# A change to a kernel

A Trainium2 kernel in raw Bass. Each change is traced through the code before it is run; then its result is given, and at the end why.

## The inputs

From the reference program:

~~~python
kernel_name = 'mk_decoder_postln_d1_seqx_r8_6158b8'
~~~

The reference program's inputs, by name, type and shape:

~~~text
x: float32 [32, 64, 128]
ctx_1024: float32 [32, 64, 128]
L0_attn_in_proj_w: float32 [384, 128]
L0_attn_in_proj_b: float32 [384]
L0_attn_out_proj_w: float32 [128, 128]
L0_attn_out_proj_b: float32 [128]
L0_xattn_Wq: float32 [128, 128]
L0_xattn_bq: float32 [128]
L0_xattn_Wk: float32 [128, 128]
L0_xattn_bk: float32 [128]
L0_xattn_Wv: float32 [128, 128]
L0_xattn_bv: float32 [128]
L0_xattn_Wo: float32 [128, 128]
L0_xattn_bo: float32 [128]
L0_ffn_sW1: float32 [1, 128, 512]
L0_ffn_sb1: float32 [1, 512]
L0_ffn_sW2: float32 [1, 512, 128]
L0_ffn_sb2: float32 [1, 128]
L0_ffn_rW1: float32 [15, 128, 256]
L0_ffn_rb1: float32 [15, 256]
L0_ffn_rW2: float32 [15, 256, 128]
L0_ffn_rb2: float32 [15, 128]
L0_ffn_gW: float32 [128, 15]
L0_ffn_gb: float32 [15]
~~~

## The kernel

This version passes the check below. Parts that the changes do not touch are left out, as marked.

~~~python
from contextlib import ExitStack
import concourse.bass as bass
from concourse import mybir
F32 = mybir.dt.float32
I32 = mybir.dt.int32
BF16 = mybir.dt.bfloat16
ALU = mybir.AluOpType
ACT = mybir.ActivationFunctionType
AX_X = mybir.AxisListType.X
P = 128
E = 128
S, B = 32, 64
T = S * B
NG = T // P
NC = 4
# ... lines 16 to 19 left out
EPS = 1e-5
W_Q, W_K, W_V, W_O, X_Q, X_K, X_V, X_O = (i * E for i in range(8))
C_ID = 0
# ... lines 23 to 32 left out
NE = 15
FE = 256
NX = NE + 2
TOPK = 3
EW = FE + 2 * E + 2
ROOM = T + P
NT = (TOPK * T + NE * (P - 1)) // P
# ... lines 40 to 61 stand in the diff
        def sem(name):
            return ctx.enter_context(nc.semaphore(name))
        psum = ctx.enter_context(nc.psum_tensor("psum", [P, 8 * 512], F32))
        bank = [psum[:, 512 * i:512 * i + 512] for i in range(8)]
# ... lines 66 to 98 left out
        expert_w = sb("expert_w", [P, NX, EW])
# ... lines 100 to 117 stand in the diff
        run_over = sb("run_over", [P, RUNS + 2])
# ... lines 119 to 128 stand in the diff
        probs_turned = turned_room[:, 0:1024].rearrange("p (a b) -> p a b", a=2)
        head_out = turned_room[:, 1024:1024 + 2 * P].rearrange("p (a b) -> p a b", a=2)
        q_heads_room = q_heads[:, :, :, :].rearrange("p a b c -> p (a b c)")
        k_heads_room = k_heads[:, :, :, :].rearrange("p a b c -> p (a b c)")
        v_blocks_room = v_blocks[:, :, :].rearrange("p b e -> p (b e)")
        x2_pre = x1_pre
        bn3 = probs[:, 2, 0:NG * 6].rearrange("p (g a) -> p g a", g=NG)
        mean_var3 = probs[:, 2, NG * 6:NG * 8].rearrange("p (g a) -> p g a", g=NG)
        rstd3 = probs[:, 2, NG * 8:NG * 9]
        nmean3 = probs[:, 2, NG * 9:NG * 10]
        var_eps3 = probs[:, 2, NG * 10:NG * 11]
        newton3 = probs[:, 2, NG * 11:NG * 12]
        selected = probs[:, 0, 0:4 * TOPK * NE].rearrange("p (a b) -> p a b", b=NE)
        one_hot = probs[:, 0, 256:256 + 4 * TOPK * NE].rearrange("p (g k e) -> p g k e", g=4, k=TOPK)
        gates = probs[:, 1, 0:NG * (NE + 1)].rearrange("p (g e) -> p g e", g=NG)
        ctx_room = expert_w[:, 0:6, 0:512]
        ctx_row, kT, v_turned = ctx_room[:, 0:2, :], ctx_room[:, 2:4, :], ctx_room[:, 4:6, :]
        x1T_room = xT
        x1T_out = x1T_room.rearrange("p (o l c t n) -> p c n l t o", o=OCT, l=4, c=NC, t=16, n=2)
        q_heads2 = q_heads_room.rearrange("p (a b h) -> p a b h", a=2, h=4)
        probs2 = k_heads_room[:, 0:3072].rearrange("p (a b) -> p a b", a=3)
# ... lines 150 to 160 stand in the diff
        b2_blocks = v_pairs_room[:, 0:8 * E].rearrange("p (h a) -> p h a", h=2)
        routed_y = [q_heads_room[:, 0:2048].rearrange("p (g e) -> p g e", e=E),
# ... lines 163 to 166 left out
        h_shared = [xT[:, :].rearrange("p (a b c) -> p a b c", a=2, b=2),
# ... lines 168 to 175 stand in the diff
        o += 4 * P
        y_tile = k_heads_room[:, o:o + NB * E].rearrange("p (a b) -> p a b", a=NB)
        ident = consts[:, C_ID:C_ID + P]
# ... lines 179 to 213 left out
        s_head_psum = sem("s_head_psum")
# ... lines 215 to 221 left out
        s_small = sem("s_small")
        s_b2 = sem("s_b2")
        s_router_ready = sem("s_router_ready")
# ... lines 225 to 230 left out
        s_chosen = sem("s_chosen")
# ... lines 232 to 246 stand in the diff
        s_staged = sem("s_staged")
# ... lines 248 to 259 stand in the diff
        s_gatesT = sem("s_gatesT")
        s_acc = sem("s_acc")
# ... lines 262 to 264 left out
        s_ln3 = sem("s_ln3")
        s_rstd3 = sem("s_rstd3")
        s_final = sem("s_final")
        s_final_v = sem("s_final_v")
# ... lines 269 to 301 left out
        s_x2 = sem("s_x2")
        block = ctx.enter_context(nc.Block(no_gpsimd_drain=True))
        SP = mybir.EngineType.SP
        SCALE1 = float(D) ** -0.5
        SCALE2 = float(E) ** -0.5
        CTX_EARLY = 5
# ... lines 308 to 324 stand in the diff
            return stage[:, t % NS, :]
        def shared_bank(k, a):
            return bank[2 * (k % 2) + a]
        def store(queue, c, i):
            dst = out.rearrange("(j c n) (h b) e -> c (n h) b j e", j=PAIRS, c=NC, h=2)[c, i, :, :, :]
            queue.dma_start(dst, acc[:, 4 * c + i, :]).then_inc(s_out, 16)
        @block.sync
        def _(sp):
# ... lines 333 to 357 left out
            sp.dma_start(x_rows[:, :, :], x_n).then_inc(s_x_rows, 16)
# ... lines 359 to 362 left out
            v_by_batch(2)
# ... lines 364 to 370 stand in the diff
            for c in range(NC):
# ... lines 372 to 376 left out
            for c in range(NC):
                for h in range(2):
                    sp.dma_start(x1[:, 4 * c + h:4 * c + 4:2, :],
                                 x1_scr.rearrange("(h q x) e -> h q x e", h=2, q=P)[h][:, 2 * c:2 * c + 2, :]
                                 ).then_inc(s_x1_loaded[c], 16)
            sp.wait_ge(s_k_heads2, OCT)
            sp.wait_ge(s_v_pairs, OCT)
# ... lines 384 to 449 stand in the diff
        def _(pe):
# ... lines 451 to 677 left out
            def shared_out(c, j):
                if j == 0:
# ... lines 680 to 683 left out
                    if c == 1:
                        pe.wait_ge(s_acc, 1)
# ... lines 686 to 692 stand in the diff
# ... lines 693 to 882 left out
            def tile_turned(t):
# ... lines 884 to 890 stand in the diff
# ... lines 891 to 896 left out
            def tile_out(t):
                pe.wait_ge(s_h_tile, t + 1)
                if t >= 2:
                    pe.wait_ge(s_y_tile, t - 1)
                for a in range(2):
                    mm = pe.matmul(bank[6 + t % 2][:, 0:E], h_tile[:, t % 2, a, :],
# ... lines 903 to 909 stand in the diff
                    tile_turned(i)
                if 1 <= i < NT + 1:
                    tile_in(i - 1)
                if i == 2:
                    pe.wait_ge(s_acc, 2)
# ... lines 915 to 920 left out
        def _(act):
# ... lines 922 to 939 left out
            def k_masked(c):
# ... lines 941 to 943 left out
                for h in range(4):
                    a = act.activation(k_heads[:, c % 2, h, :], bank[1][:, :], ACT.Identity, bias=bias_k_masked[:, h:h + 1],
                                       scale=m_h4[:, h:h + 1])
                a.then_inc(s_k_heads, 1)
            def exps(g):
                act.wait_ge(s_shifted, g + 1)
                if g >= 3:
                    act.wait_ge(s_probs_turned, g - 2)
                act.activation(probs[:, g % 3, :], bank[2 + g % 2][:, :], ACT.Exp, scale=SCALE1).then_inc(s_exps, 1)
            def u_out(g):
                act.wait_ge(s_head_psum, g + 1)
# ... lines 955 to 1024 left out
            def x2T_out(c):
                act.wait_ge(s_x2_turned, c + 1)
                act.copy(x2T[:, 512 * c:512 * c + 512], bank[CHAIN_BANK[c]]).then_inc(s_x2T, 1)
            def x2_apply(c):
                act.wait_ge(s_nmean2, c + 1)
                for j in range(4):
                    act.activation(x2[:, 4 * c + j, :], x2_pre[:, c % 2, j, :], ACT.Identity, bias=nmean2[:, c % 2, j:j + 1],
                                   scale=rstd2[:, c % 2, j:j + 1]).then_inc(s_x2, 1)
# ... lines 1033 to 1042 stand in the diff
                    act.wait_ge(s_cross_proj, c - 1)
                act.copy(o_rowsT[:, c % 2, :], bank[CHAIN_BANK[c]]).then_inc(s_o_rowsT, 1)
            def gates_out(h):
                act.wait_ge(s_gates_turned, h + 1)
                act.copy(gatesT[:, h, :], bank[7][:, P * h:P * h + P]).then_inc(s_gatesT, 1)
# ... lines 1048 to 1084 left out
            u_out(5)
            exps(9)
            exps(10)
            k_masked(3)
            exps(11)
            u_out(6)
            u_out(7)
            exps(12)
# ... lines 1093 to 1105 left out
            u_out(15)
            x1T_by_octet(2)
            x1T_by_octet(3)
            k_masked2(2)
            q_masked_first(slice(0, 2))
            q_masked_first(slice(2, 8))
            v_apart(2)
            exps2(0)
# ... lines 1114 to 1130 left out
            x2_apply(0)
# ... lines 1132 to 1138 stand in the diff
            exp_logits(0)
# ... lines 1140 to 1155 left out
            exps2(15)
# ... lines 1157 to 1163 stand in the diff
            u2_out(15)
# ... lines 1165 to 1167 left out
            shared_gelu(1)
# ... lines 1169 to 1177 stand in the diff
            shared_gelu(4)
# ... lines 1179 to 1182 left out
            def applied3(first, count, half):
                act.wait_ge(s_nmean3, half)
                for g in range(first, first + count):
# ... lines 1186 to 1192 stand in the diff
                    t = i
# ... lines 1194 to 1196 left out
                    for a in range(2):
                        ins = act.activation(h_tile[:, t % 2, a, :], bank[2 + t % 2][:, P * a:P * a + P], ACT.Gelu,
                                             bias=tile_weights(t)[:, EW - 2 + a:EW - 1 + a])
                    ins.then_inc(s_h_tile, 1)
                if i >= 1:
# ... lines 1202 to 1217 stand in the diff
            dve.memset(ones[:, :], 1.0).then_inc(s_ones, 1)
# ... lines 1219 to 1221 left out
            dve.tensor_tensor(bias_k_masked[:, :], m_h4, bias_cols[:, 1:2].broadcast_to([P, 4]), ALU.mult).then_inc(s_prep, 1)
            dve.memset(mean_var2[:, :, :, 2:3], EPS)
            dve.memset(more_sum[:, 0, :], 0.0)
            dve.memset(totals[:, 1, :], 1.0)
            dve.memset(run_over[:, 0:1], 1.0)
# ... lines 1227 to 1233 stand in the diff
                dve.wait_ge(s_first_proj, 2)
                for h in range(4):
                    ins = dve.tensor_scalar(k_heads[:, 0, h, 0:P], bank[5][:, 0:P], m_h4[:, h:h + 1], bias_k_masked[:, h:h + 1],
                                            ALU.mult, ALU.add)
                ins.then_inc(s_k_start, 1)
# ... lines 1239 to 1390 left out
            def routed(ins):
                step[0] += 1
                ins.then_inc(s_routed, 1)
                dve.wait_ge(s_routed, step[0])
            def route_top(c):
# ... lines 1396 to 1416 left out
                dve.tensor_tensor(route_exp[:, :, :], route_in[:, :, 0:NE + TOPK],
                                  route_in[:, :, NE:NE + 1].broadcast_to([P, 4, NE + TOPK]), ALU.subtract).then_inc(s_logits_shifted, 1)
            def route_slots(c):
                dve.wait_ge(s_ranks, c + 1)
                dve.tensor_tensor(selected[:, :, :].rearrange("p (g k) e -> p g k e", k=TOPK), one_hot[:, :, :, :],
                                  bank[CHAIN_BANK[c]][:, 0:64].rearrange("p (g e) -> p g e", e=16)[:, :, 0:NE]
                                  .unsqueeze(2).broadcast_to([P, 4, TOPK, NE]), ALU.mult).then_inc(s_selected, 1)
                dve.wait_ge(s_selected, c + 1)
                with nc.allow_low_precision(reason="whole numbers below 2**24"):
# ... lines 1426 to 1449 stand in the diff
                                         in0=x2[:, 4 * c:4 * c + 4, :], scalar=2.0,
                                         in1=bank[SHARED_BANK[c]].rearrange("p (g e) -> p g e", e=E),
                                         op0=ALU.mult, op1=ALU.add).then_inc(s_acc, 1)
# ... lines 1453 to 1597 left out
# ... lines 1598 to 1609 stand in the diff
            flat = totals[:, 2:NL, :].rearrange("p c e -> p (c e)")
            routed(dve.tensor_tensor(by_level, flat.unsqueeze(2).broadcast_to([P, NC * NE, NJ]),
# ... lines 1612 to 1614 left out
            for c in range(NL):
                ins = dve.tensor_tensor(by_expert[:, c, :, :], totals[:, c, :].unsqueeze(1).broadcast_to([P, NE, NE]),
# ... lines 1617 to 1626 stand in the diff
            routed(dve.tensor_tensor(totals[:, :, :], totals[:, :, :], run_end[:, :, :], ALU.subtract))
# ... lines 1628 to 1631 left out
            routed(dve.tensor_tensor(run_data[:, :, :], run_data[:, :, :],
                                     run_over[:, 0:RUNS + 1].unsqueeze(1).broadcast_to([P, 2, RUNS + 1]), ALU.mult))
# ... lines 1634 to 1640 stand in the diff
            def expert_staged(t, expert_of):
                if t % 4 == 0:
                    expert_of = nc.values_load_multi_w_load_instructions(
                        tile_of(t, 1), engines=[mybir.EngineType.DVE], min_val=0, max_val=NE,
                        skip_runtime_bounds_check_because="the table counts the experts that end before the tile")[1]
                if t >= NS:
                    dve.wait_ge(s_tile_out, t - NS + 1)
# ... lines 1648 to 1659 stand in the diff
                    dve.wait_ge(s_tile_psum, t - 1)
# ... lines 1661 to 1686 stand in the diff
                    ins = dve.bn_stats(bn3[:, 4 * c + j, :], acc[:, 4 * c + j, :])
                ins.then_inc(s_y_sum, 1)
                dve.wait_ge(s_y_sum, 4 * c + TOPK + 1)
                for j in range(4):
                    ins = dve.bn_aggr(mean_var3[:, 4 * c + j, :], bn3[:, 4 * c + j, :])
# ... lines 1692 to 1700 stand in the diff
                routed(dve.tensor_scalar(rstd3[:, gs].bitcast(I32), var_eps3[:, gs].bitcast(I32), 1, None, ALU.logical_shift_right))
                routed(dve.tensor_scalar(rstd3[:, gs].bitcast(I32), rstd3[:, gs].bitcast(I32), -1.0, float(0x5f3759df),
                                         ALU.mult, ALU.add))
            def root_newton(c0, c1):
                gs = slice(4 * c0, 4 * c1)
                routed(dve.scalar_tensor_tensor(out=newton3[:, gs], in0=var_eps3[:, gs], scalar=-0.5, in1=rstd3[:, gs],
                                                op0=ALU.mult, op1=ALU.mult))
                routed(dve.tensor_tensor(newton3[:, gs], newton3[:, gs], rstd3[:, gs], ALU.mult))
                routed(dve.scalar_tensor_tensor(out=rstd3[:, gs], in0=newton3[:, gs], scalar=1.5, in1=rstd3[:, gs],
                                                op0=ALU.add, op1=ALU.mult))
            def sum_mean(c0, c1):
                gs = slice(4 * c0, 4 * c1)
                dve.scalar_tensor_tensor(out=nmean3[:, gs], in0=mean_var3[:, gs, 0], scalar=-1.0,
                                         in1=rstd3[:, gs], op0=ALU.mult, op1=ALU.mult).then_inc(s_nmean3, 1)
            def sum_applied(first, count, root):
                dve.wait_ge(s_nmean3, root)
                for g in range(first, first + count):
                    dve.tensor_scalar(acc[:, g, :], acc[:, g, :], rstd3[:, g:g + 1], nmean3[:, g:g + 1],
                                      ALU.mult, ALU.add).then_inc(s_final_v, 1)
# ... lines 1720 to 1723 left out
            for t in range(NT):
                xinT_out(t)
                if t == 3:
# ... lines 1727 to 1759 stand in the diff
            sum_applied(4 * (NC - 1), 2, 3)
        @block.gpsimd
        def _(pool):
            pool.memset(v_blocks[:, B // 4:B, :].rearrange("p b e -> p (b e)"), 0.0).then_inc(s_v_zero, 1)
            pool.memset(minus_half[:, :], -0.5)
            def x_biased(c):
                if c == 0:
                    pool.wait_ge(s_x_rows, 16)
                    pool.wait_ge(s_bias_rows, 16)
                pool.tensor_tensor(x_rows[:, 4 * c:4 * c + 4, :], x_rows[:, 4 * c:4 * c + 4, :],
                                   bias_rows[:, R_BO:R_BO + E].unsqueeze(1).broadcast_to([P, 4, E]), ALU.add).then_inc(s_x_biased, 1)
            def normalise(g):
                pool.wait_ge(s_inv_sums, 2 * (g + 1))
                pool.tensor_tensor(probs[:, g % 3, :].rearrange("p (a t) -> p a t", t=S),
                                   probs[:, g % 3, :].rearrange("p (a t) -> p a t", t=S),
                                   inv_sums[:, g % 2, :].unsqueeze(2).broadcast_to([P, 16, S]), ALU.mult).then_inc(s_probs, 1)
# ... lines 1776 to 1785 left out
            def x1_biased(c):
                pool.wait_ge(s_x1_loaded[c], 32)
                pool.tensor_tensor(x1[:, 4 * c:4 * c + 4, :], x1[:, 4 * c:4 * c + 4, :],
                                   bias_rows[:, R_XO:R_XO + E].unsqueeze(1).broadcast_to([P, 4, E]), ALU.add).then_inc(s_x1_biased, 1)
# ... lines 1790 to 1792 left out
            def scatter(first, count):
                for n in range(first, first + count):
# ... lines 1795 to 1806 stand in the diff
# ... lines 1807 to 1854 left out
# ... lines 1855 to 1870 stand in the diff
        return np.asarray(inputs[name])
# ... lines 1872 to 1891 left out
        axis=1).astype(np.float32)
# ... lines 1893 to 1905 left out
    a["g_b"] = f("L0_ffn_gb")
# ... lines 1907 to 1914 stand in the diff
# ... lines 1915 to 1924 left out
~~~

## The check

Each version is built for the chip and then run in the instruction-level simulator with its race detector on. The run must end, and the outputs must be finite and agree with the reference within bounds. A version can fail by a data race, a semaphore race, a deadlock, NaN or inf, wrong values, a read of memory that it has not written, or a refusal by the build. The simulator fills memory that was never written with NaN and refuses most reads of bytes that still belong to an earlier tile.

## Change 1, to the kernel above

~~~diff
--- before.py
+++ after.py
@@ -40,22 +40,21 @@
 TABLE = NT + -NT % 4
 NL = NC + 2
 RUNS = NL * NE
-DONE_BY = tuple((4 * P * TOPK * (c + 1) + NE * (P - 1)) // P for c in range(NC))
 SOON = (NC - 1) * 4 * TOPK
 NB = 8
+NY = 4
 NS = 5
-XW = E + 2
-ROWS = NE * ROOM + P
+ROWS = NE * ROOM + TABLE * P
 K_IOTA, K_BASE, K_T, K_TP, K_J = 0, NE, 2 * NE, 2 * NE + TABLE, 2 * NE + 2 * TABLE
 K_L = K_J + T // P
 K_FIRST = K_L + NE * NE
 K_RUN = K_FIRST + NE
 K_END = K_RUN + RUNS + 1
-def build(nc, x_t, x_n, ctx_k, ctx_v, w_pack, c_pack, b_row, e_w, e_b2, g_w, g_b, k_row, dst_rows, out):
+def build(nc, x_t, x_n, ctx_k, ctx_v, w_pack, c_pack, b_row, e_w, e_b2, g_w, g_b, k_row, out):
     v_scr = nc.dram_tensor("v_scr", [T, E], F32).ap()
     x1_scr = nc.dram_tensor("x1_scr", [T, E], F32).ap()
-    x_srt = nc.dram_tensor("x_srt", [ROWS, XW], F32).ap()
-    y_tok = nc.dram_tensor("y_tok", [NT * P + TOPK * T, E], F32).ap()
+    x_srt = nc.dram_tensor("x_srt", [ROWS, E], F32).ap()
+    y_srt = nc.dram_tensor("y_srt", [ROWS, E], F32).ap()
     with ExitStack() as ctx:
         def sb(name, shape, dt=F32):
             return ctx.enter_context(nc.sbuf_tensor(name, shape, dt))
@@ -100,18 +99,15 @@
         router_w = sb("router_w", [P, NE])
         router_b = sb("router_b", [P, NE])
         row_consts = sb("row_consts", [P, K_END])
-        result_rows = sb("result_rows", [P, NG * TOPK + TABLE], I32)
         tri = sb("tri", [P, P], BF16)
         ones = sb("ones", [P, P], BF16)
-        pad = sb("pad", [P, XW])
+        gate_cols = sb("gate_cols", [P, NG, TOPK])
         route_in = sb("route_in", [P, 4, NE + 8])
         route_exp = sb("route_exp", [P, 4, NE + TOPK])
         chosen = sb("chosen", [P, NG, NE], BF16)
         chosen_sum = sb("chosen_sum", [P, NE])
         carry = sb("carry", [P, NC + 1, NE], BF16)
-        y_rows = sb("y_rows", [P, TABLE], I32)
         slot = sb("slot", [P, NG * TOPK], mybir.dt.uint32)
-        ends = sb("ends", [P, NE], I32)
         totals = sb("totals", [P, NL, NE])
         more_sum = sb("more_sum", [P, NL + 1, NE])
         run_end = sb("run_end", [P, NL, NE])
@@ -119,10 +115,11 @@
         run_data = sb("run_data", [P, 2, RUNS + 1])
         tile_data = sb("tile_data", [P, 32])
         t_data = sb("t_data", [P, 32], I32)
-        used_f = sb("used_f", [1, TABLE])
-        done_count = sb("done_count", [1, 2])
+        late_f = sb("late_f", [1, NB])
+        used_f = sb("used_f", [1, NC, TABLE])
         t_late = sb("t_late", [1, NB], I32)
-        t_landed = sb("t_landed", [1, 2, NB], I32)
+        passed = sb("passed", [1, NC])
+        t_landed = sb("t_landed", [1, NC, NY], I32)
         logit_sum = sb("logit_sum", [P, NG])
         top_experts = sb("top_experts", [P, 4, 8], mybir.dt.uint32)
         x1 = x_rows
@@ -150,11 +147,10 @@
         o_rowsT = k_heads_room[:, 3072:4096].rearrange("p (a b) -> p a b", a=2)
         out_cols = turned_room[:, :].rearrange("p (a b) -> p a b", a=2)
         out_rows = v_rows[:, :, :].rearrange("p g e -> p (g e)").rearrange("p (a b) -> p a b", a=2)
-        o = NG * TOPK * XW
+        o = NG * TOPK * P
         q_row = v_blocks_room[:, o:o + 512]
         qT = v_blocks_room[:, o + 512:o + 1536].rearrange("p (a b) -> p a b", a=2)
-        payloads = v_blocks_room[:, 0:NG * TOPK * XW].rearrange("p (g k e) -> p g k e", g=NG, k=TOPK)
-        x2 = payloads[:, :, 0, 0:E]
+        x2 = v_blocks_room[:, 0:NG * E].rearrange("p (g e) -> p g e", g=NG)
         acc = x_rows
         ctx_kv_room = k_heads2[:, :, :, :].rearrange("p a o m -> p (a o m)")
         v_pairs_room = v_pairs[:, :, :, :, :].rearrange("p g a b c -> p (g a b c)")
@@ -168,8 +164,8 @@
                     turned_room[:, :].rearrange("p (a b c) -> p a b c", a=2, b=2)]
         table_room = k_heads_room[:, 0:RUNS * NE]
         stage = ctx_kv_room[:, 0:NS * EW].rearrange("p (a b) -> p a b", a=NS)
-        x_tile = k_heads_room[:, 0:NB * XW].rearrange("p (a b) -> p a b", a=NB)
-        o = NB * XW
+        x_tile = k_heads_room[:, 0:NB * E].rearrange("p (a b) -> p a b", a=NB)
+        o = NB * E
         x_tileT = k_heads_room[:, o:o + 2 * P].rearrange("p (a b) -> p a b", a=2)
         o += 2 * P
         h_tile = k_heads_room[:, o:o + 4 * P].rearrange("p (a f b) -> p a f b", a=2, f=2)
@@ -232,15 +228,13 @@
         s_ranks = sem("s_ranks")
         s_slots = sem("s_slots")
         s_selected = sem("s_selected")
-        s_payload_gates = sem("s_payload_gates")
-        s_payloads = sem("s_payloads")
         s_scattered = sem("s_scattered")
         s_ends = sem("s_ends")
-        s_filled = sem("s_filled")
         s_late_rows = sem("s_late_rows")
         s_late = sem("s_late")
         s_tables = sem("s_tables")
         s_landed = sem("s_landed")
+        s_pass = sem("s_pass")
         s_x_tile = [sem(f"s_x_tile{k}") for k in range(NB)]
         s_tile_turned = sem("s_tile_turned")
         s_x_tileT = sem("s_x_tileT")
@@ -248,12 +242,11 @@
         s_tile_psum = sem("s_tile_psum")
         s_h_tile = sem("s_h_tile")
         s_tile_out = sem("s_tile_out")
-        s_y_rows = sem("s_y_rows")
         s_y_tile = sem("s_y_tile")
-        s_y_scattered = [sem(f"s_y_scattered{k}") for k in range(NB)]
-        s_y_loaded = [sem(f"s_y_loaded{c}") for c in range(NC - 1)]
+        s_y_stored = [sem(f"s_y_stored{k}") for k in range(NY)]
+        s_y_got = [sem(f"s_y_got{c}") for c in range(NC - 1)]
         s_y_sum = sem("s_y_sum")
-        s_y_last = [sem(f"s_y_last{k}") for k in range(TOPK)]
+        s_y_last = [sem(f"s_y_last{j}") for j in range(4)]
         s_nmean3 = sem("s_nmean3")
         s_gates = sem("s_gates")
         s_gates_turned = sem("s_gates_turned")
@@ -308,17 +301,9 @@
         LAST_BANK = (7, 1, 2, 3)
         NORM_V = 14
         CHAIN_BANK = (5, 4, 5, 4)
-        RELOAD_LAG = 9
-        RELOAD_LAST = 57
-        SUMS_AT = (39, 48, 57)
-        ROOTS_AT = 52
+        SUMS_AT = (42, 57)
         SHARED_TILES = (8, 14, 20, 26)
         SHARED_BANK = (6, 6, 5, 4)
-        def reload_y(queue, c):
-            for k in range(TOPK):
-                queue.dma_start(routed_y[k][:, 4 * c:4 * c + 4, :],
-                                y_tok[NT * P:NT * P + TOPK * T, :].rearrange("(k p g) e -> k p g e", g=NG, p=P)[k][:, 4 * c:4 * c + 4, :]
-                                ).then_inc(s_y_loaded[c] if c < NC - 1 else s_y_last[k], 16)
         def tile_of(m, what):
             return t_data[m // 32 * 32 + what:m // 32 * 32 + what + 1, m % 32:m % 32 + 4]
         def tile_weights(t):
@@ -364,7 +349,6 @@
             v_by_batch(3)
             ctx_loaded(1, 0)
             ctx_loaded(1, 1)
-            sp.dma_start(result_rows[:, :], dst_rows).then_inc(s_small, 16)
             sp.dma_start(router_w[:, :], g_w).then_inc(s_small, 16)
             sp.dma_start(router_b[:, :], g_b.partition_broadcast(P)).then_inc(s_small, 16)
             sp.dma_start(row_consts[:, :], k_row.partition_broadcast(P)).then_inc(s_small, 16)
@@ -384,66 +368,44 @@
             sp.dma_start(expert_w[:, :, :], e_w.rearrange("x p f -> p x f")).then_inc(s_expert_w, 16)
             sp.wait_ge(s_out_psum, NP)
             sp.dma_start(b2_blocks, e_b2.rearrange("p (h a) -> p h a", h=2)).then_inc(s_b2, 16)
-            sp.wait_ge(s_router_ready, 5)
-            sp.dma_start(x_srt[NE * ROOM:ROWS, :], pad[:, :]).then_inc(s_filled, 16)
-            sp.wait_ge(s_ends, 1)
-            for e in range(0, NE, 4):
-                k = min(4, NE - e)
-                ends_of = nc.values_load_multi_w_load_instructions(
-                    ends[0:1, e:e + k], engines=[SP], min_val=0, max_val=NE * ROOM - P,
-                    skip_runtime_bounds_check_because="an expert has room for every token")[1]
-                for j in range(k):
-                    sp.dma_start(x_srt[bass.ds(ends_of[j], P), :], pad[:, :]).then_inc(s_filled, 16)
-            def landed_by(n, least):
-                return [sp.value_load(t_landed[0:1, n, k:k + 1], min_val=16 * (least // NB), max_val=16 * (TABLE // NB))
-                        for k in range(NB)]
             late_rows = 16 * (1 + TOPK * NG - SOON)
             sp.wait_ge(s_late, 1)
-            rows_of = [sp.value_load(t_late[0:1, k:k + 1], min_val=16, max_val=late_rows) for k in range(NB)]
+            rows_of = [sp.value_load(t_late[0:1, k:k + 1], min_val=16, max_val=late_rows) for k in (3, 7)]
             sp.wait_ge(s_tables, 1)
-            sp.wait_ge(s_filled, 16 * (NE + 1))
             sp.wait_ge(s_scattered, 16 * (SOON - 1))
+            def row_of(t):
+                return nc.values_load_multi_w_load_instructions(
+                    tile_of(t, 0), engines=[SP], min_val=0, max_val=NE * ROOM + P * (TABLE - 1),
+                    skip_runtime_bounds_check_because="the table ends at the last tile's row")[1]
+            def x_loaded(t, rows):
+                sp.dma_start(x_tile[:, t % NB, :], x_srt[bass.ds(rows[t // 4][t % 4], P), :]).then_inc(s_x_tile[t % NB], 16)
+            def y_stored(t, rows):
+                sp.wait_ge(s_y_tile, t + 1)
+                if t >= NY:
+                    sp.wait_ge(s_y_stored[t % NY], 16 * (t // NY))
+                sp.dma_start(y_srt[bass.ds(rows[t // 4][t % 4], P), :], y_tile[:, t % NB, :]).then_inc(s_y_stored[t % NY], 16)
+            rows = {}
+            for t in range(NB):
+                if t % 4 == 0:
+                    rows[t // 4] = row_of(t)
+                    sp.wait_ge(s_late_rows, rows_of[t // 4])
+                x_loaded(t, rows)
+            sp.wait_ge(s_late_rows, late_rows)
             for t in range(NT):
-                if t % 4 == 0:
-                    row_of = nc.values_load_multi_w_load_instructions(
-                        tile_of(t, 0), engines=[SP], min_val=0, max_val=NE * ROOM,
-                        skip_runtime_bounds_check_because="the table ends at the last tile's row")[1]
-                if t < NB:
-                    sp.wait_ge(s_late_rows, rows_of[t])
-                else:
-                    if t == NB:
-                        sp.wait_ge(s_late_rows, late_rows)
-                    sp.wait_ge(s_y_tile, t - NB + 1)
-                    sp.wait_ge(s_y_rows, (t - NB) // 4 + 1)
-                sp.dma_start(x_tile[:, t % NB, :], x_srt[bass.ds(row_of[t % 4], P), :]).then_inc(s_x_tile[t % NB], 16)
-                if t == NB - 1:
-                    sp.wait_ge(s_landed, 1)
-                    landed = landed_by(0, NE)
-                if t == 2 * NB:
-                    landed_all = landed_by(1, TOPK * T // P)
-                for c in range(NC - 2):
-                    if t == DONE_BY[c] + RELOAD_LAG:
-                        for k in range(NB):
-                            sp.wait_ge(s_y_scattered[k], 16 * -(-(DONE_BY[c] - k) // NB))
-                        reload_y(sp, c)
-                if t == RELOAD_LAST:
-                    for k in range(NB):
-                        sp.wait_ge(s_y_scattered[k], landed[k])
-                    reload_y(sp, NC - 2)
-            for g in range(4):
+                if t + NB < NT:
+                    if t % 4 == 0:
+                        rows[(t + NB) // 4] = row_of(t + NB)
+                    sp.wait_ge(s_tile_turned, t + 1)
+                    x_loaded(t + NB, rows)
+                y_stored(t, rows)
+                if t % 4 == 3:
+                    del rows[t // 4]
+            for c in range(NC - 1):
+                for g in range(4):
+                    sp.wait_ge(s_final, 4 * c + g + 1)
+                    store(sp, c, g)
+            for g in range(2):
                 sp.wait_ge(s_final_v, g + 1)
-                store(sp, 0, g)
-            for k in range(NB):
-                sp.wait_ge(s_y_scattered[k], landed_all[k])
-            reload_y(sp, NC - 1)
-            for g in range(4):
-                sp.wait_ge(s_final, g + 1)
-                store(sp, 1, g)
-            for g in range(4):
-                sp.wait_ge(s_final, 5 + g)
-                store(sp, NC - 2, g)
-            for g in range(2):
-                sp.wait_ge(s_final_v, 5 + g)
                 store(sp, NC - 1, g)
             sp.wait_ge(s_out, 16 * NC * PAIRS)
         @block.tensor
@@ -686,7 +648,7 @@
                     if c == 2:
                         pe.wait_ge(s_selected, NC - 1)
                     if c == NC - 1:
-                        pe.wait_ge(s_ends, 2)
+                        pe.wait_ge(s_ends, 1)
                     pe.matmul(bank[SHARED_BANK[c]][:, :], gatesT[:, c // 2, :], b2_blocks[:, c % 2, :], start=True, stop=False,
                               skip_group_check=True)
                 o = bank[SHARED_BANK[c]][:, E * j:E * j + E]
@@ -884,7 +846,7 @@
                 pe.wait_ge(s_x_tile[t % NB], 16 * (t // NB + 1))
                 if t >= 2:
                     pe.wait_ge(s_x_tileT, t - 1)
-                pe.transpose(bank[t % 2][:, 0:P], x_tile[:, t % NB, 0:E], ident).then_inc(s_tile_turned, 1)
+                pe.transpose(bank[t % 2][:, 0:P], x_tile[:, t % NB, :], ident).then_inc(s_tile_turned, 1)
             def tile_in(t):
                 pe.wait_ge(s_x_tileT, t + 1)
                 pe.wait_ge(s_staged, t + 1)
@@ -903,7 +865,7 @@
                                    tile_weights(t)[:, FE + E * a:FE + E * a + E], start=(a == 0), stop=(a == 1))
                 mm.then_inc(s_tile_out, 1)
             pe.wait_ge(s_h_shared, 4 * NC)
-            pe.wait_ge(s_ends, 2)
+            pe.wait_ge(s_ends, 1)
             pe.wait_ge(s_slots, NC)
             for i in range(NT + 2):
                 if i < NT:
@@ -1033,10 +995,6 @@
             def exp_logits(c):
                 act.wait_ge(s_logits_shifted, 2 * c + 2)
                 act.activation(route_exp[:, :, :], route_exp[:, :, :], ACT.Exp).then_inc(s_logit_exps, 1)
-            def payload(c):
-                act.wait_ge(s_x2, 4 * c + 4)
-                for k in range(1, TOPK):
-                    act.copy(payloads[:, 4 * c:4 * c + 4, k, 0:E], x2[:, 4 * c:4 * c + 4, :]).then_inc(s_payloads, 1)
             def orT_out(c):
                 act.wait_ge(s_o_turned, c + 1)
                 if c >= 2:
@@ -1132,7 +1090,6 @@
             u2_out(4)
             x2T_out(0)
             exps2(8)
-            payload(0)
             q_masked2(3, range(0, 2))
             u2_out(5)
             u2_out(6)
@@ -1157,7 +1114,6 @@
             u2_out(12)
             orT_out(2)
             u2_out(13)
-            payload(1)
             exp_logits(1)
             shared_gelu(0)
             u2_out(14)
@@ -1169,9 +1125,7 @@
             x2_apply(3)
             gates_out(0)
             exp_logits(2)
-            payload(2)
             x2T_out(3)
-            payload(3)
             exp_logits(3)
             shared_gelu(2)
             shared_gelu(3)
@@ -1186,7 +1140,7 @@
                     act.activation(acc[:, g, :], acc[:, g, :], ACT.Identity, bias=nmean3[:, g:g + 1],
                                    scale=rstd3[:, g:g + 1]).then_inc(s_final, 1)
             def root3():
-                act.wait_ge(s_ln3, 2 * NC + 1)
+                act.wait_ge(s_ln3, 2 * NC)
                 act.activation(rstd3[:, 4 * (NC - 1):NG], rstd3[:, 4 * (NC - 1):NG], ACT.Sqrt).then_inc(s_rstd3, 1)
             for i in range(NT + 1):
                 if i < NT:
@@ -1202,16 +1156,14 @@
                     t = i - 1
                     act.wait_ge(s_tile_out, t + 1)
                     if t >= NB:
-                        act.wait_ge(s_y_scattered[t % NB], 16 * (t // NB))
-                    act.activation(y_tile[:, t % NB, :], bank[6 + t % 2][:, 0:E], ACT.Copy,
-                                   scale=x_tile[:, t % NB, E:E + 1]).then_inc(s_y_tile, 1)
-                if i in (ROOTS_AT + 4, ROOTS_AT + 5):
-                    applied3(4 + 2 * (i - ROOTS_AT - 4), 2, 1)
+                        act.wait_ge(s_y_stored[t % NY], 16 * ((t - NB) // NY + 1))
+                    act.copy(y_tile[:, t % NB, :], bank[6 + t % 2][:, 0:E]).then_inc(s_y_tile, 1)
+            applied3(0, 4 * (NC - 2), 1)
             applied3(4 * (NC - 2), 4, 2)
             root3()
             applied3(NG - 2, 2, 3)
             for g in range(2):
-                act.wait_ge(s_final, 9 + g)
+                act.wait_ge(s_final, 4 * (NC - 1) + 1 + g)
                 store(act, NC - 1, 2 + g)
         @block.vector
         def _(dve):
@@ -1227,7 +1179,6 @@
             dve.memset(run_over[:, RUNS + 1:RUNS + 2], 0.0)
             dve.memset(run_data[:, 0, RUNS:RUNS + 1], float(NE * ROOM))
             dve.memset(tile_data[:, :], 0.0)
-            dve.memset(pad[:, :], 0.0).then_inc(s_router_ready, 1)
             dve.tensor_copy(tri[:, :], consts[:, C_TRI:C_TRI + P]).then_inc(s_router_ready, 1)
             def k_masked_first():
                 dve.wait_ge(s_prep, 2)
@@ -1426,24 +1377,20 @@
                     dve.tensor_reduce(slot[:, 12 * c:12 * c + 12], selected[:, :, :], AX_X, ALU.add).then_inc(s_slots, 1)
             def route_gates(c):
                 lsc = logit_sum[:, 4 * c:4 * c + 4]
-                gate = payloads[:, 4 * c:4 * c + 4, :, E]
+                gate = gate_cols[:, 4 * c:4 * c + 4, :]
                 dve.wait_ge(s_logit_exps, c + 1)
                 routed(dve.tensor_reduce(lsc, route_exp[:, :, 0:NE], AX_X, ALU.add))
                 routed(dve.reciprocal(lsc, lsc))
-                dve.tensor_tensor(gate, route_exp[:, :, NE:NE + TOPK], lsc.unsqueeze(2).broadcast_to([P, 4, TOPK]),
-                                  ALU.mult).then_inc(s_payload_gates, 1)
+                dve.tensor_tensor(gate, route_exp[:, :, NE:NE + TOPK], lsc.unsqueeze(2).broadcast_to([P, 4, TOPK]), ALU.mult)
                 routed(dve.tensor_tensor(route_in[:, :, 0:NE], route_exp[:, :, 0:NE], lsc.unsqueeze(2).broadcast_to([P, 4, NE]), ALU.mult))
                 dve.tensor_tensor(gates[:, 4 * c:4 * c + 4, 0:NE], route_in[:, :, 0:NE], chosen[:, 4 * c:4 * c + 4, :],
                                   ALU.mult).then_inc(s_gates, 1)
             def router_ready():
                 dve.memset(gates[:, :, NE:NE + 1], 1.0).then_inc(s_router_ready, 1)
-                dve.wait_ge(s_small, 64)
+                dve.wait_ge(s_small, 48)
                 dve.tensor_copy(run_data[:, 1, :], row_consts[:, K_RUN:K_END])
                 dve.tensor_scalar(carry[:, 0, :], row_consts[:, K_BASE:K_BASE + NE], 1.0 / P, None, ALU.mult).then_inc(s_router_ready, 1)
-                dve.wait_ge(s_head_psum, NG)
-                dve.tensor_copy(payloads[:, :, :, E + 1].bitcast(I32),
-                                result_rows[:, 0:NG * TOPK].rearrange("p (g k) -> p g k", k=TOPK)).then_inc(s_router_ready, 1)
-                dve.wait_ge(s_router_ready, 5)
+                dve.wait_ge(s_router_ready, 3)
             def shared_result(c):
                 dve.wait_ge(s_shared_out, c + 1)
                 dve.scalar_tensor_tensor(out=acc[:, 4 * c:4 * c + 4, :],
@@ -1598,12 +1545,11 @@
             route_slots(3)
             count_bank = bank[CHAIN_BANK[3]]
             so_far = count_bank[:, 64:64 + NC * NE].rearrange("p (c e) -> p c e", c=NC)
-            dve.tensor_copy(ends[:, :], so_far[:, NC - 1, :]).then_inc(s_ends, 1)
             dve.tensor_tensor(totals[:, 0, :], so_far[:, NC - 2, :], row_consts[:, K_FIRST:K_FIRST + NE], ALU.is_ge)
             dve.tensor_tensor(totals[:, 2:NL, :], so_far, row_consts[:, K_BASE:K_BASE + NE].unsqueeze(1).broadcast_to([P, NC, NE]),
                               ALU.subtract).then_inc(s_ends, 1)
             shared_result(0)
-            dve.wait_ge(s_ends, 2)
+            dve.wait_ge(s_ends, 1)
             NJ = T // P - 1
             by_level = table_room[:, 0:NC * NE * NJ].rearrange("p (r j) -> p r j", j=NJ)
             by_expert = table_room.rearrange("p (c e j) -> p c e j", c=NL, j=NE)
@@ -1617,10 +1563,10 @@
                                         row_consts[:, K_L:K_FIRST].rearrange("p (e j) -> p e j", j=NE), ALU.mult)
             routed(ins)
             routed(dve.tensor_reduce(more_sum[:, 1:NL + 1, :], by_expert, AX_X, ALU.add))
-            dve.tensor_scalar(used_f[:, 0:NB], row_consts[0:1, K_T:K_T + NB], more_sum[0:1, 1, NE - 1:NE],
+            dve.tensor_scalar(late_f[:, :], row_consts[0:1, K_T:K_T + NB], more_sum[0:1, 1, NE - 1:NE],
                               float(16 * (TOPK * NG - SOON)), ALU.is_ge, ALU.mult)
             routed(dve.tensor_tensor(run_end[:, :, :], more_sum[:, 1:NL + 1, :], more_sum[:, 0:NL, :], ALU.subtract))
-            dve.tensor_scalar(t_late[:, :], used_f[:, 0:NB], 16.0, None, ALU.add).then_inc(s_late, 1)
+            dve.tensor_scalar(t_late[:, :], late_f[:, :], 16.0, None, ALU.add).then_inc(s_late, 1)
             routed(dve.tensor_tensor(run_end[:, :, :], run_end[:, :, :],
                                      more_sum[:, 0:NL, NE - 1:NE].broadcast_to([P, NL, NE]), ALU.add))
             dve.tensor_scalar(run_over[:, 1:RUNS + 1], run_end[:, :, :].rearrange("p c e -> p (c e)"), place, None, ALU.is_le)
@@ -1634,7 +1580,6 @@
             routed(dve.tensor_reduce(tile_data[:, 0:2], run_data[:, :, :], AX_X, ALU.add))
             routed(dve.scalar_tensor_tensor(out=tile_data[:, 0:1], in0=place, scalar=float(P), in1=tile_data[:, 0:1],
                                             op0=ALU.mult, op1=ALU.add))
-            routed(dve.tensor_scalar(tile_data[:, 0:1], tile_data[:, 0:1], float(NE * ROOM), None, ALU.min))
             routed(dve.transpose(run_data[0:64, 0, 0:32], tile_data[0:64, :]))
             dve.tensor_copy(t_data[0:64, :], run_data[0:64, 0, 0:32]).then_inc(s_tables, 1)
             dve.wait_ge(s_tables, 1)
@@ -1648,12 +1593,6 @@
                 dve.tensor_copy(stage[:, t % NS, :],
                                 expert_w[:, bass.ds(expert_of[t % 4], 1), :].rearrange("p a b -> p (a b)")).then_inc(s_staged, 1)
                 return expert_of
-            def tile_rows(first):
-                n = min(4, NT - first)
-                for t in range(first, first + n):
-                    dve.wait_ge(s_x_tile[t % NB], 16 * (t // NB + 1))
-                dve.tensor_tensor(y_rows[:, first:first + n], x_tile[:, first % NB:first % NB + n, E + 1].bitcast(I32),
-                                  result_rows[:, NG * TOPK + first:NG * TOPK + first + n], ALU.max).then_inc(s_y_rows, 1)
             def xinT_out(t):
                 dve.wait_ge(s_tile_turned, t + 1)
                 if t >= 2:
@@ -1661,26 +1600,37 @@
                 dve.tensor_copy(x_tileT[:, t % 2, :], bank[t % 2][:, 0:P]).then_inc(s_x_tileT, 1)
             expert_of = None
             def tiles_landed():
-                routed(dve.tensor_copy(done_count[:, :], more_sum[0:1, NL - 1:NL + 1, NE - 1]))
-                for n in range(2):
-                    routed(dve.tensor_scalar(used_f[:, :], row_consts[0:1, K_T:K_T + TABLE], done_count[:, n:n + 1], 16.0,
-                                             ALU.is_lt, ALU.mult))
-                    with nc.allow_low_precision(reason="whole numbers below 2**24"):
-                        ins = dve.tensor_reduce(t_landed[0:1, n, :], used_f[:, :].rearrange("p (j k) -> p k j", k=NB), AX_X, ALU.add)
-                    if n == 0:
-                        routed(ins)
-                ins.then_inc(s_landed, 1)
+                routed(dve.tensor_tensor(used_f[:, :, :], row_consts[0:1, K_T:K_T + TABLE].unsqueeze(1).broadcast_to([1, NC, TABLE]),
+                                         more_sum[0:1, NL + 1 - NC:NL + 1, NE - 1:NE].broadcast_to([1, NC, TABLE]), ALU.is_lt))
+                routed(dve.tensor_scalar(used_f[:, :, :], used_f[:, :, :], 16.0, None, ALU.mult))
+                with nc.allow_low_precision(reason="whole numbers below 2**24"):
+                    dve.tensor_reduce(t_landed[0:1, :, :], used_f[:, :, :].rearrange("p c (j k) -> p c k j", k=NY),
+                                      AX_X, ALU.add).then_inc(s_landed, 1)
             def added(c, k):
-                if c < NC - 1:
-                    dve.wait_ge(s_y_loaded[c], 16 * TOPK)
-                else:
-                    dve.wait_ge(s_y_last[k], 16)
                 if k == 0:
+                    dve.wait_ge(s_y_got[c], 16 * 4 * TOPK)
                     dve.wait_ge(s_acc, c + 1)
+                    dve.wait_ge(s_gates, NC)
                 else:
                     dve.wait_ge(s_y_sum, 4 * c + k)
-                dve.tensor_tensor(acc[:, 4 * c:4 * c + 4, :], acc[:, 4 * c:4 * c + 4, :],
-                                  routed_y[k][:, 4 * c:4 * c + 4, :], ALU.add).then_inc(s_y_sum, 1)
+                for g in range(4 * c, 4 * c + 4):
+                    ins = dve.scalar_tensor_tensor(out=acc[:, g, :], in0=routed_y[k][:, g, :], scalar=gate_cols[:, g, k:k + 1],
+                                                   in1=acc[:, g, :], op0=ALU.mult, op1=ALU.add)
+                ins.then_inc(s_y_sum, 1)
+            def added_last(j):
+                g = 4 * (NC - 1) + j
+                dve.wait_ge(s_y_last[j], 16 * TOPK)
+                for k in range(TOPK):
+                    routed(dve.scalar_tensor_tensor(out=acc[:, g, :], in0=routed_y[k][:, g, :], scalar=gate_cols[:, g, k:k + 1],
+                                                    in1=acc[:, g, :], op0=ALU.mult, op1=ALU.add))
+                routed(dve.bn_stats(bn3[:, g, :], acc[:, g, :]))
+                dve.bn_aggr(mean_var3[:, g, :], bn3[:, g, :]).then_inc(s_y_sum, 1)
+            def last_stats():
+                gs = slice(4 * (NC - 1), NG)
+                dve.wait_ge(s_y_sum, 4 * (NC - 1) + 4)
+                dve.tensor_scalar(var_eps3[:, gs], mean_var3[:, gs, 1], EPS, None, ALU.add).then_inc(s_ln3, 1)
+                dve.wait_ge(s_ln3, 2 * (NC - 1) + 1)
+                dve.reciprocal(rstd3[:, gs], var_eps3[:, gs]).then_inc(s_ln3, 1)
             def sum_stats(c):
                 dve.wait_ge(s_y_sum, 4 * c + TOPK)
                 for j in range(4):
@@ -1692,9 +1642,6 @@
                 ins.then_inc(s_ln3, 1)
                 dve.wait_ge(s_ln3, 2 * c + 1)
                 dve.tensor_scalar(var_eps3[:, 4 * c:4 * c + 4], mean_var3[:, 4 * c:4 * c + 4, 1], EPS, None, ALU.add).then_inc(s_ln3, 1)
-                if c == NC - 1:
-                    dve.wait_ge(s_ln3, 2 * c + 2)
-                    dve.reciprocal(rstd3[:, 4 * c:4 * c + 4], var_eps3[:, 4 * c:4 * c + 4]).then_inc(s_ln3, 1)
             def root_seed(c0, c1):
                 gs = slice(4 * c0, 4 * c1)
                 dve.wait_ge(s_ln3, 2 * c1)
@@ -1727,33 +1674,28 @@
                     shared_result(2)
                 if t == SHARED_TILES[-1] + 2:
                     shared_result(NC - 1)
-                if t % 4 == 1:
-                    tile_rows(t - 1)
-                if t == ROOTS_AT:
-                    root_seed(0, NC - 2)
-                    root_newton(0, NC - 2)
-                if t == ROOTS_AT + 1:
-                    root_newton(0, NC - 2)
-                if t == ROOTS_AT + 2:
-                    root_newton(0, NC - 2)
-                    sum_mean(0, NC - 2)
-                if t == ROOTS_AT + 3:
-                    sum_applied(0, 4, 1)
-                for c in range(NC - 1):
+                for c in range(NC - 2):
                     if t - SUMS_AT[c] in (0, 1, 2):
                         added(c, t - SUMS_AT[c])
                     if t == SUMS_AT[c] + 3:
                         sum_stats(c)
                 if NS <= t + 2 < NT:
                     expert_of = expert_staged(t + 2, expert_of)
+            root_seed(0, NC - 2)
+            for n in range(3):
+                root_newton(0, NC - 2)
+            sum_mean(0, NC - 2)
+            for k in range(TOPK):
+                added(NC - 2, k)
+            sum_stats(NC - 2)
             root_seed(NC - 2, NC - 1)
             for n in range(3):
                 root_newton(NC - 2, NC - 1)
             sum_mean(NC - 2, NC - 1)
-            added(NC - 1, 0)
-            added(NC - 1, 1)
-            added(NC - 1, 2)
-            sum_stats(NC - 1)
+            dve.wait_ge(s_acc, NC)
+            for j in range(4):
+                added_last(j)
+            last_stats()
             dve.wait_ge(s_rstd3, 1)
             root_newton(NC - 1, NC)
             sum_mean(NC - 1, NC)
@@ -1795,12 +1737,11 @@
                     g, k = n // TOPK, n % TOPK
                     if n % 12 == 0:
                         pool.wait_ge(s_slots, g // 4 + 1)
-                        pool.wait_ge(s_payload_gates, g // 4 + 1)
-                        pool.wait_ge(s_payloads, 2 * (g // 4) + 2)
+                        pool.wait_ge(s_x2, g + 4)
                     if n == SOON:
                         pool.wait_ge(s_late_rows, 16)
                     pool.indirect_dma_start(out=x_srt, out_offset=bass.IndirectOffsetOnAxis(
-                        ap=slot[:, n:n + 1], axis=0), in_=payloads[:, g, k, :], in_offset=None).then_inc(s_scattered if 1 <= n < SOON else s_late_rows, 16)
+                        ap=slot[:, n:n + 1], axis=0), in_=x2[:, g, :], in_offset=None).then_inc(s_scattered if 1 <= n < SOON else s_late_rows, 16)
             normalise(0)
             normalise(1)
             normalise(2)
@@ -1855,16 +1796,20 @@
             scatter(15, 3)
             rsqrt2(3)
             scatter(18, 30)
-            for t in range(NT):
-                pool.wait_ge(s_y_tile, t + 1)
-                pool.wait_ge(s_y_rows, t // 4 + 1)
-                pool.indirect_dma_start(out=y_tok, out_offset=bass.IndirectOffsetOnAxis(
-                    ap=y_rows[:, t:t + 1].bitcast(mybir.dt.uint32), axis=0),
-                    in_=y_tile[:, t % NB, :], in_offset=None).then_inc(s_y_scattered[t % NB], 16)
+            pool.wait_ge(s_landed, 1)
+            landed = [[pool.value_load(t_landed[0:1, c, k:k + 1], min_val=16 * (max(NE, 4 * TOPK * (c + 1)) // NY),
+                                       max_val=16 * (TABLE // NY)) for k in range(NY)] for c in range(NC)]
+            for c in range(NC):
+                for k in range(NY):
+                    pool.wait_ge(s_y_stored[k], landed[c][k])
+                pool.engine_nop()
+                for n in range(4 * TOPK * c, 4 * TOPK * (c + 1)):
+                    g, k = n // TOPK, n % TOPK
+                    pool.indirect_dma_start(out=routed_y[k][:, g, :], out_offset=None, in_=y_srt,
+                                            in_offset=bass.IndirectOffsetOnAxis(ap=slot[:, n:n + 1], axis=0)
+                                            ).then_inc(s_y_got[c] if c < NC - 1 else s_y_last[g % 4], 16)
             pool.wait_ge(s_scattered, 16 * (SOON - 1))
             pool.wait_ge(s_late_rows, 16 * (1 + TOPK * NG - SOON))
-            for k in range(NB):
-                pool.wait_ge(s_y_scattered[k], 16 * len(range(k, NT, NB)))
 def layout(inputs):
     import numpy as np
     def f(name):
@@ -1907,8 +1852,6 @@
     e, t = np.arange(NE), np.arange(TABLE)
     a["k_row"] = np.concatenate([e, ROOM * e, t, P * t, P * np.arange(T // P),
                                  (e[None, :] <= e[:, None]).ravel(), ROOM * e + P, np.tile(e, NL), [NE]]).astype(np.float32)
-    rows = NT * P + np.arange(TOPK)[None, None, :] * T + np.arange(NG)[None, :, None] + NG * p[:, None, None]
-    a["dst_rows"] = np.concatenate([rows.reshape(P, NG * TOPK), P * t[None, :] + p[:, None]], axis=1).astype(np.int32)
     return {k: np.ascontiguousarray(v) for k, v in a.items()}
 def kernel(**inputs):
     import numpy as np
~~~

### Trace

**Step 1. Hunks, in order.**
- Constants: `DONE_BY` and `XW` go, `NY = 4` arrives, and `ROWS = NE * ROOM + TABLE * P`. `x_srt` narrows to E, and `y_srt` replaces `y_tok`.
- SBUF: `result_rows`, `pad`, `y_rows`, `ends`, `done_count` go; `gate_cols`, `late_f`, a wider `used_f`, `passed`, a new `t_landed` arrive.
- Views: `x2` becomes contiguous; `q_row`, `qT` and the `x_tile` family move down.
- Semaphores: the payload and fill ones, `s_y_rows`, `s_y_scattered` and `s_y_loaded` go; `s_y_stored[4]`, `s_y_got`, `s_y_last[4]`, `s_pass` arrive.
- SP: the pad fills and reloads go; x tiles are prefetched eight ahead and y tiles stored by row.
- PE: `s_ends` waits drop to 1, and the transpose reads the whole `x_tile` slot.
- ACT: `payload` goes, y becomes a plain copy, the final application moves.
- DVE: gates go to `gate_cols`; counts, adds and statistics change.
- Pool: scatters send `x2`; gathers from `y_srt` replace scatters.
- Host: `dst_rows` goes.

**Step 2. Sizes and views.** T=2048, NG=16, NT=(6144+1905)//128=62, TABLE=64. The x tiles take 0:1024 of `k_heads_room`, `x_tileT` 1024:1280, `h_tile` 1280:1792, `y_tile` 1792:2816. These do not overlap. `table_room` covers 0:1350, and the first x load follows `sp.wait_ge(s_tables, 1)`, which DVE raises after its table work. `x2` takes 0:2048 of `v_blocks_room`, while `q_row` starts at 6144. SBUF shrinks: about 1.3 KiB leaves, about 1 KiB arrives.

**Step 3. Do the startup counts still close?** `s_small` has three printed DMAs, 48, and DVE waits 48. `s_router_ready` gets tri 1, gates 2, carry 3, and DVE waits 3. `s_ends` has one increment, after both reads of the count bank on DVE, and the printed waits ask for 1. PE's router lines are left out, so any wait on these semaphores there is not visible.

**Step 4. Scatter into x_srt.** For n=0, 12, 24, 36 Pool waits `s_x2` at 4, 8, 12, 16, matching the four increments of each `x2_apply(c)`. `s_scattered` gets n=1..35, and SP waits 16*35. `s_late_rows` gets n=0 plus twelve, 208 in all, and n=36 waits for the first 16. `t_late` is 16 or 208; `rows_of` takes entries 3 and 7, the last tile of each group of four, so a group waits for its strictest member.

**Step 5. x tile ring.** Tiles 0..7 load first. At t=0 SP reads rows 8..11, waits `s_tile_turned` 1 and loads tile 8 into slot 0, whose reader was transpose 0. At t=52 it reads entries 60..63, within the table. At t=53 tile 61 enters slot 5. Each `s_x_tile[k]` has one DMA in flight, since transpose t has already waited for its load. At most three row groups live at once; `del rows[t // 4]` drops a finished one.

**Step 6. y ring.** `y_stored(0)` waits `s_y_tile` 1. At t=4 SP waits `s_y_stored[0]` 16 before adding to that semaphore. At t=61 it waits `s_y_stored[1]` at 240. ACT for t=8 waits `s_y_stored[0]` at 16, which is store 0; for t=61 it waits `s_y_stored[1]` at 16*((53//4)+1)=224, which is store 53. The reused slot is free each time. One DMA per semaphore is in flight, which answers the Trainium skill's DMA warning about two sharing one semaphore.

**Step 7. Can unused tiles collide or leave the tensor?** An unused tile's row is NE*ROOM + 128*t, at most NE*ROOM+128*61, within `ROWS`. The removed `ALU.min` would have put them all on one row; without it their stores are disjoint.

**Step 8. Landed counts.** NL=6, so chunks 0..3 read `more_sum` entries 3..6; the old pair read 5 and 6 for the last two chunks, so the mapping agrees. `(j k) -> k j` counts tiles t=4j+k below the total, times 16. Chunk 0 with 15 tiles gives 64, 64, 64, 48, and its lower bound is 48; the upper bound is 256. Pool waits for all four before gathering, so every slot row read was stored. Later stores go to other rows.

**Step 9. Can DVE block the tiles its gather needs?** Chunk 0 needs at most (1536+1905)//128=26 tiles, and DVE waits at t=42. Chunk 1 needs at most 38, and DVE waits at 57. Chunks 2 and 3 are waited for after the loop. No cycle.

**Step 10. Gather destinations.** The gathers may start before the old reload at t=35. `routed_y[0]` is `q_heads_room[:, 0:2048]`, an attention buffer; the other two definitions are left out, so their last readers cannot be checked.

**Step 11. Sums and roots.** Each chunk below the last gets 12 gathers, 192, as waited. `s_y_sum` adds three adds and one stats increment per chunk, reaching 12, then four from `added_last`, 16 as `last_stats` waits. `s_ln3` is 6, then 7, then 8, matching `2 * NC` in `root3`. Each `s_y_last[j]` gets 48. `wait_ge(s_gates, NC)` follows the gate writes. The product of `[P, E]` SBUF data with a `[P, 1]` scalar is ordinary VectorE form.

**Step 12. Output.** `s_nmean3` reaches 1, 2, 3. ACT applies groups 0..7, 8..11, 14 and 15, and `s_final` ends at 14. SP waits 1..12, ACT 13 and 14, and DVE supplies 12 and 13 by `s_final_v`. All sixteen stores are issued.

**Step 13. What replaces the pad?** Nothing printed. A partial tile reads `x_srt` rows beyond its expert's tokens, and an unused tile reads 128 unwritten rows, so NaN enters `x_tile`. Does it reach a token? The PE transpose mode moves a padding row to one column; `tile_in` contracts features, so that column stays separate; `tile_out` turns it into one y row. Gathers read only `slot` rows. A transpose evaluated as ordinary arithmetic would spread NaN through 0*NaN; the Trainium skill calls it a transpose mode but does not say how NaN passes. The old pad also supplied zero destination indices for the row scatter, a need now gone.

**Step 14. Weighing.** Counts, rings and printed orders close. The riskiest new access is the load of unwritten `x_srt` rows; it is contained by gathering only through `ap=slot[:, n:n + 1]`, provided the transpose moves values and discarded NaN is tolerated. If not, NaN is the first failure. Next comes an unseen `routed_y` reader. The forecast leans to a pass, with NaN as the main alternative.

Verdict before the run: it passes the check (chance of passing: 62 in 100).

### Result

The version produced NaN or inf.

~~~text
NonfiniteError: x_srt has 4480 nan elements, 27.34375%
~~~

## Trying a fix

Step 13 found it: no zero fill replaces `pad`. The message's 4480 elements of `x_srt` are 35 rows of E = 128, and 27.34375% makes the read 16384 elements, one `[P, E]` tile load. Partial tiles and the now separate rows of unused tiles both need filling.

~~~diff
--- before.py
+++ after.py
@@ -102,4 +102,6 @@
         tri = sb("tri", [P, P], BF16)
         ones = sb("ones", [P, P], BF16)
+        pad = sb("pad", [P, NC * TABLE])
+        ends = sb("ends", [P, NE], I32)
         gate_cols = sb("gate_cols", [P, NG, TOPK])
         route_in = sb("route_in", [P, 4, NE + 8])
@@ -117,5 +119,5 @@
         t_data = sb("t_data", [P, 32], I32)
         late_f = sb("late_f", [1, NB])
-        used_f = sb("used_f", [1, NC, TABLE])
+        used_f = pad[0:1, :].rearrange("p (c t) -> p c t", c=NC)
         t_late = sb("t_late", [1, NB], I32)
         passed = sb("passed", [1, NC])
@@ -231,4 +233,5 @@
         s_scattered = sem("s_scattered")
         s_ends = sem("s_ends")
+        s_filled = sem("s_filled")
         s_late_rows = sem("s_late_rows")
         s_late = sem("s_late")
@@ -303,4 +306,5 @@
         CHAIN_BANK = (5, 4, 5, 4)
         SUMS_AT = (42, 57)
+        FILLS = NE + NT - TOPK * T // P
         SHARED_TILES = (8, 14, 20, 26)
         SHARED_BANK = (6, 6, 5, 4)
@@ -369,8 +373,20 @@
             sp.wait_ge(s_out_psum, NP)
             sp.dma_start(b2_blocks, e_b2.rearrange("p (h a) -> p h a", h=2)).then_inc(s_b2, 16)
+            sp.wait_ge(s_router_ready, 3)
+            for t in range(TOPK * T // P, NT):
+                sp.dma_start(x_srt[NE * ROOM + P * t:NE * ROOM + P * t + P, :], pad[:, 0:E]).then_inc(s_filled, 16)
+            sp.wait_ge(s_ends, 1)
+            for e in range(0, NE, 4):
+                k = min(4, NE - e)
+                ends_of = nc.values_load_multi_w_load_instructions(
+                    ends[0:1, e:e + k], engines=[SP], min_val=0, max_val=NE * ROOM - P,
+                    skip_runtime_bounds_check_because="an expert has room for every token")[1]
+                for j in range(k):
+                    sp.dma_start(x_srt[bass.ds(ends_of[j], P), :], pad[:, 0:E]).then_inc(s_filled, 16)
             late_rows = 16 * (1 + TOPK * NG - SOON)
             sp.wait_ge(s_late, 1)
             rows_of = [sp.value_load(t_late[0:1, k:k + 1], min_val=16, max_val=late_rows) for k in (3, 7)]
             sp.wait_ge(s_tables, 1)
+            sp.wait_ge(s_filled, 16 * FILLS)
             sp.wait_ge(s_scattered, 16 * (SOON - 1))
             def row_of(t):
@@ -1180,4 +1196,5 @@
             dve.memset(run_data[:, 0, RUNS:RUNS + 1], float(NE * ROOM))
             dve.memset(tile_data[:, :], 0.0)
+            dve.memset(pad[:, :], 0.0)
             dve.tensor_copy(tri[:, :], consts[:, C_TRI:C_TRI + P]).then_inc(s_router_ready, 1)
             def k_masked_first():
@@ -1546,4 +1563,5 @@
             count_bank = bank[CHAIN_BANK[3]]
             so_far = count_bank[:, 64:64 + NC * NE].rearrange("p (c e) -> p c e", c=NC)
+            dve.tensor_copy(ends[:, :], so_far[:, NC - 1, :])
             dve.tensor_tensor(totals[:, 0, :], so_far[:, NC - 2, :], row_consts[:, K_FIRST:K_FIRST + NE], ALU.is_ge)
             dve.tensor_tensor(totals[:, 2:NL, :], so_far, row_consts[:, K_BASE:K_BASE + NE].unsqueeze(1).broadcast_to([P, NC, NE]),
@@ -1601,4 +1619,5 @@
             expert_of = None
             def tiles_landed():
+                dve.wait_ge(s_filled, 16 * FILLS)
                 routed(dve.tensor_tensor(used_f[:, :, :], row_consts[0:1, K_T:K_T + TABLE].unsqueeze(1).broadcast_to([1, NC, TABLE]),
                                          more_sum[0:1, NL + 1 - NC:NL + 1, NE - 1:NE].broadcast_to([1, NC, TABLE]), ALU.is_lt))
~~~

Fifteen fills zero the P rows after each expert's end and fourteen zero the rows of tiles 48 to 61; SP waits for all 29 before its first load. `pad` shares its 1 KiB with `used_f`, which DVE writes only after `s_filled`, so SBUF stays below the old total. `ends` is written before the one `s_ends` increment. Remaining risks are the gathers from `y_srt` and unseen readers of `routed_y`, which the first fault may have hidden. Chance of passing: 76 in 100.

The patched version passed the check.

The run confirms that zeroing the rows past each expert's end and the rows of tiles 48 to 61 closes the fault; the patched version was not run on a chip. The patch cures it: the loads now read written rows. It gives up the removal of `pad`, `ends` and the fills, and, since `pad` shares bytes with `used_f`, makes DVE wait for all 29 fills in `tiles_landed`. No run tested that wait or either group of fills alone.

## Why change 1 failed

The deciding rule is the check's: the simulator fills memory that was never written with NaN, and a DMA load of such rows from a float32 DRAM buffer fails at the load, as `NonfiniteError` reports for `x_srt`. Before the change, `sp.wait_ge(s_filled, 16 * (NE + 1))` held the loads until the fills had landed, and `ALU.min` sent every unused tile to the one filled block. What the rows would hold on a chip was not run. Their y rows are never gathered, so harm there is unclear.

The trace in hindsight. Step 13 reached the right place, but then asked only "Does it reach a token?", and step 14 closed the load through `ap=slot[:, n:n + 1]`, provided that discarded NaN is tolerated. The stated check fails a read of unwritten memory, and the first DMA that reads such a row is already that read; nothing downstream needed tracing. The removed fills, the kept load of `P` rows in `x_loaded`, and scatters that write only token rows showed it before the run: 6144 token rows are spread over 15 experts, so an expert's last tile is exactly full only by chance.

Step 2's sizes hold when a resized buffer counts by its growth: 1292 bytes per partition leave (448 + 520 + 256 + 60, and 8 of `done_count`) and 1008 arrive (192 + 32 + 16, and the 768 by which `used_f` grows). The other recounted figures (208, 240, 224, 48, 26 and 38) hold, and the patched version passed with the rings, landed counts and gathers as traced.

To carry over. When a change removes padding writes to a DRAM buffer that is later loaded in whole tiles, check each load against the rows still written; under this check, the read itself fails even if the padding results are discarded.
